# A change to a kernel

A Trainium2 kernel in raw Bass. Each change is traced through the code before it is run; then its result is given, and at the end why.

## The inputs

From the reference program:

~~~python
kernel_name = 'mk_early_fusion_d1_tok_img768_r4_62c36d'
~~~

The reference program's inputs, by name, type and shape:

~~~text
x: float32 [4, 32, 128, 128]
txt: float32 [4, 128, 192]
L0_tok_conv_w: float32 [128, 32, 8, 8]
L0_tok_conv_b: float32 [128]
L0_tok_ln1_g: float32 [2, 128]
L0_tok_ln1_b: float32 [2, 128]
L0_tok_qkv_w: float32 [2, 128, 1536]
L0_tok_out_w: float32 [2, 512, 128]
L0_tok_out_b: float32 [2, 128]
L0_tok_ln2_g: float32 [2, 128]
L0_tok_ln2_b: float32 [2, 128]
L0_tok_ff1_w: float32 [2, 128, 512]
L0_tok_ff1_b: float32 [2, 512]
L0_tok_ff2_w: float32 [2, 512, 128]
L0_tok_ff2_b: float32 [2, 128]
L0_tok_lnf_g: float32 [128]
L0_tok_lnf_b: float32 [128]
L0_tok_head_w: float32 [128, 192]
L0_tok_head_b: float32 [192]
L0_attn_g: float32 [512, 512]
L0_attn_attention_mask: float32 [1, 512]
L0_attn_Wq: float32 [192, 192]
L0_attn_bq: float32 [192]
L0_attn_Wv: float32 [192, 192]
L0_attn_bv: float32 [192]
L0_ffn_norm_scale: float32 [192]
L0_ffn_gate_w: float32 [16, 192]
L0_ffn_gate_b: float32 [16]
L0_ffn_mlp1_w: float32 [16, 768, 192]
L0_ffn_mlp1_b: float32 [16, 768]
L0_ffn_mlp2_w: float32 [16, 192, 384]
L0_ffn_mlp2_b: float32 [16, 192]
~~~

## The kernel

This version passes the check below. Parts that the changes do not touch are left out, as marked.

~~~python
import concourse.bass as bass
from concourse import mybir
from contextlib import ExitStack
import math
P = 128
NB, NPIX, D, KT = 4, 256, 128, 16
NT_IMG = NB * NPIX // P
LAYERS, INNER, HD, MLP = 2, 512, 64, 512
NPAIR = INNER // P
C, NH, DH = 192, 12, 16
NT = 12
KEYB = 12
QS = 1536
CB = C - P
QG = 4
QW = QS // QG
STK = 52
STKW = 68
ROW2 = 64
E, TOPK, FF = 16, 4, 384
BUCKET = QS + P
SPARE = E * BUCKET
MT = (TOPK * QS - E) // P + E
NSPARE = MT - TOPK * NT
COMB = C
TOKEN = C + E
RW = C + E + 1
DUMP = NT * P
LANE = [("conv", 0)]
# ... lines 30 to 32 left out
FIRST_LANE = LANE + [("S0", 0), ("S1", 0), ("S2", 0)]
TEXT_LANE = [("N", 0), ("PT", 0), ("PP", 0)]
def schedule():
    lanes = [(len(LANE) - 5 + i, TEXT_LANE, None, (6 * i + 2, 6 * i + 5)) for i in range(2)]
    lanes += [(b, LANE if b else FIRST_LANE, b, (3 * b, 3 * b + 1)) for b in range(NB)]
    return [(*lane[slot - start], b, tiles) for slot in range(len(LANE) + NB - 1)
            for start, lane, b, tiles in lanes if 0 <= slot - start < len(lane)]
NORMS = ("conv", "C", "D2", "H", "N")
ACC_JOBS = {"conv": 2, "A": 2, "K": 1, "C": 2, "D2": 2, "H": 2, "PP": 2}
ACT_JOBS = {"T": 1, "A": 2, "D1": 2, "PT": 1}
TOK_ACC = sum(ACC_JOBS.get(_s, 0) for _s, *_ in schedule())
def fusion_kernel(nc, patches, conv_w, cols, rows, qkv_w, out_w, ff1_w, ff2_w, head_w, txt,
                  wqv_a, wqv_b, gate_a, gate_b, nscale, w1_a, w1_b, w2, b2, out, xs):
    f32, f16, i32, u32 = mybir.dt.float32, mybir.dt.float16, mybir.dt.int32, mybir.dt.uint32
    ALU, ACT, AX = mybir.AluOpType, mybir.ActivationFunctionType, mybir.AxisListType
    ctx = ExitStack()
    with ctx:
        def sb(name, shape, dt=f32):
            return ctx.enter_context(nc.sbuf_tensor(name, shape, dt))
        def sem(name):
            return ctx.enter_context(nc.semaphore(name))
        ps = ctx.enter_context(nc.psum_tensor("ps", [P, 8 * 512], f32))
        def bank(i):
            return ps[:, i * 512:(i + 1) * 512]
        big = sb("big", [P, E * 2 * 768 + E * 3 * C])
        at = [0]
        def carve(n):
            at[0] += n
            return big[:, at[0] - n:at[0]]
# ... lines 62 to 77 left out
        mid = sb("mid", [P, 8448 + NH * STKW])
# ... lines 79 to 91 left out
        wqva_sb = mid[:, 6144:6528]
        wqvb_sb = mid[0:CB + 1, 6528:6912]
        hnT_both = mid[:, 6912:7424].rearrange("p (s n) -> p s n", s=2)
        hnT = [hnT_both[:, s, :] for s in range(2)]
        h_nrm = [mid[:, 7424 + 192 * i:7616 + 192 * i] for i in range(2)]
        rows_sb = mid[:, 7808:7808 + 5 * D]
        done_e = mid[0:1, 0:MT * E].rearrange("p (j e) -> p j e", j=MT)
        done_t = mid[0:1, MT * E:2 * MT * E].rearrange("p (j e) -> p j e", j=MT)
        over = mid[:, 2 * MT * E:2 * MT * E + E * NT].rearrange("p (e t) -> p e t", e=E)
        ej, sj, rowj, tmpj = [mid[0:1, 2304 + MT * i:2304 + MT * (i + 1)] for i in range(4)]
        combT = mid[0:E, 2560:2560 + NT * P]
        b2_sb = mid[0:E, 4096:4096 + C]
        iota_j = mid[0:1, 8448:8448 + MT]
        edges = mid[:, 8512:8512 + NT]
        xt = [mid[:, 6272 + i * RW:6272 + (i + 1) * RW] for i in range(2)]
        w_all = mid[:, 6720:6720 + MT]
        tok_all = mid[:, 6784:6784 + MT]
        tok_idx = [mid[:, 6848 + i:6849 + i].bitcast(u32) for i in range(2)]
        xtT = [mid[:, 384 + i * 256:640 + i * 256] for i in range(2)]
# ... lines 111 to 120 left out
        ident = sb("ident", [P, P])
        ident16 = sb("ident16", [P, P], f16)
        ones = sb("ones", [P, P])
        tri = sb("tri", [P, P])
        zero_rows = sb("zero_rows", [P, RW])
# ... lines 126 to 129 left out
        token_no = sb("token_no", [P, NT])
        bucket0 = sb("bucket0", [P, E])
# ... lines 132 to 140 left out
        cnt, tiles_e, ends = [qn[:, 16 * i:16 * i + 16] for i in range(3)]
# ... lines 142 to 152 left out
        ej_i, row_i = [o_nrm[0:1, MT * i:MT * (i + 1)].bitcast(i32) for i in range(2)]
        pad0_i = mid[0:1, 8528:8528 + E].bitcast(i32)
# ... lines 155 to 161 left out
        bank_mark = sb("bank_mark", [P, 1])
# ... lines 163 to 169 left out
        slot_e = sb("slot_e", [P, E])
        slot_oh = sb("slot_oh", [P, TOPK, E])
        comb_all = sb("comb_all", [P, NT, E])
# ... lines 173 to 198 left out
        stack_ready, tr_ready, tr_taken = sem("stack_ready"), sem("tr_ready"), sem("tr_taken")
# ... lines 200 to 202 left out
        onrm_ready, h_ready = sem("onrm_ready"), sem("h_ready")
        lmv_ready, lrstd_ready = sem("lmv_ready"), sem("lrstd_ready")
        ms_ready, rms_ready = sem("ms_ready"), sem("rms_ready")
        t_ready, mask_ready, slots_ready, rows_out = (sem("t_ready"), sem("mask_ready"), sem("slots_ready"),
                                                      sem("rows_out"))
        base_ready = sem("base_ready")
        plan_ready = sem("plan_ready")
        cnt_ready = sem("cnt_ready")
        pads_out = sem("pads_out")
        x_in, x_read = [sem("x_in0"), sem("x_in1")], sem("x_read")
        b2_in, xT_ones, x_copied = sem("b2_in"), sem("xT_ones"), sem("x_copied")
        xT_ready = sem("xT_ready")
        h_done, glu_ready, lin_ready, sig_ready = sem("h_done"), sem("glu_ready"), sem("lin_ready"), sem("sig_ready")
# ... lines 216 to 220 left out
        combT_psum, combT_ready = sem("combT_psum"), sem("combT_ready")
        bias_psum, bias_added = sem("bias_psum"), sem("bias_added")
        out_init, plan_consts = sem("out_init"), sem("plan_consts")
        NCONST = 18
        TR7 = 7
        def tr_base(r):
            return r * TR7 + 6
        def held_wait(eng, s, value):
            if not isinstance(value, int):
                value = eng.snap(value)
                eng.wait_ge(consts_ready, NCONST)
            eng.wait_ge(s, value)
        class Chain:
            def __init__(self, eng, s):
                self.eng, self.sem, self.base, self.n = eng, s, 0, 0
            def __call__(self, ins, held=False):
                self.n += 1
                ins.then_inc(self.sem, 1)
                (held_wait if held else type(self.eng).wait_ge)(self.eng, self.sem, self.base + self.n)
            def rebase(self, base):
                self.base, self.n = base, 0
        DVE_STEPS = 22
        POOL_STEPS = 2
        block = ctx.enter_context(nc.Block())
        @block.sync
        def _(sp):
# ... lines 247 to 250 left out
            for dst, src, s in ((rows_sb, rows[:, 0:5 * D].broadcast_to([P, 5 * D]), rows_in), (cols_sb[:], cols, cols_in),
# ... lines 252 to 255 left out
                                (headb_sb, rows[:, 5 * D:5 * D + C].broadcast_to([P, C]), headb_in)):
                sp.dma_start(dst, src).then_inc(s, 16)
            for dst, src in ((wqva_sb, wqv_a), (wqvb_sb, wqv_b), (gatea_sb[:], gate_a), (gateb_sb[:], gate_b),
                             (nscale_sb[:], nscale.broadcast_to([P, C]))):
                sp.dma_start(dst, src).then_inc(small_in, 16)
            for b in range(NB):
                sp.dma_start(h_res[:, 3 * b + 2, :], txt[b]).then_inc(small_in, 16)
            sp.wait_ge(acc_taken, TOK_ACC)
            for e in range(0, E, 4):
                sp.dma_start(w1a_sb[:, e * 768:(e + 4) * 768], w1_a[:, e * 768:(e + 4) * 768]).then_inc(w_in, 16)
                sp.dma_start(w1b_sb[0:CB + 1, e * 768:(e + 4) * 768], w1_b[:, e * 768:(e + 4) * 768]).then_inc(w_in, 16)
                sp.dma_start(w2_sb[:, e * 3 * C:(e + 4) * 3 * C], w2[:, e * 3 * C:(e + 4) * 3 * C]).then_inc(w_in, 16)
            sp.wait_ge(cnt_ready, 1)
            for e in range(E):
                first = sp.value_load(pad0_i[0:1, e:e + 1], min_val=0, max_val=SPARE - 2 * P)
                sp.dma_start(xs[bass.ds(first, 2 * P), :].rearrange("(t p) c -> p t c", p=P),
                             zero_rows[:].unsqueeze(1).broadcast_to([P, 2, RW])).then_inc(pads_out, 16)
            sp.wait_ge(probs_used, NT * KEYB)
            sp.dma_start(b2_sb, b2).then_inc(b2_in, 16)
            sp.wait_ge(rows_out, 16 * (TOPK * NT + 2))
            sp.wait_ge(plan_ready, 1)
            def load_rows(j, r, free=True):
                if free:
                    sp.wait_ge(x_read, j - 1)
                    sp.wait_ge(x_copied, j - 1)
                row = sp.value_load(row_i[0:1, bass.ds(j, 1)], min_val=0, max_val=SPARE + (NSPARE - 1) * P)
                sp.dma_start(xt[r], xs[bass.ds(row, P), :]).then_inc(x_in[r], 16)
            load_rows(0, 0, False)
            load_rows(1, 1, False)
# ... lines 285 to 289 left out
        def _(pool):
# ... lines 291 to 320 left out
            def ln_rstd(i, n):
                pool.wait_ge(mv_ready, i + 1)
                step(nc.gpsimd.tensor_scalar(vps[:, 0:n], mv[:, 0:n, 1], 1e-5, None, ALU.add))
                nc.gpsimd.tensor_tensor(rstd[:, 0:n], vps[:, 0:n], nhalf[:, 0:n], ALU.pow).then_inc(rstd_ready, 1)
            def norm_root(n):
                pool.wait_ge(ss_ready, n + 1)
                nc.gpsimd.tensor_tensor(nrm[:], ss[:], phalf[:, 0:NH], ALU.pow).then_inc(nrm_ready, 1)
# ... lines 328 to 359 left out
            def head_v(n, r):
                nc.gpsimd.tensor_copy(vhead[r][:, :, 0:DH], qv[:, :, bass.ds(n * DH + C, DH)]).then_inc(vhead_ready, 1)
            def route(r, par):
                pool.wait_ge(onrm_ready, r + 1)
                hr = h_res[:, bass.ds(r, 1), :].rearrange("p a c -> p (a c)")
                nc.gpsimd.tensor_tensor(hr, hr, o_nrm[:], ALU.add).then_inc(h_ready, 1)
            def route2(r, par):
                hr = h_res[:, bass.ds(r, 1), :].rearrange("p a c -> p (a c)")
                held_wait(pool, lmv_ready, r + 1)
                step(nc.gpsimd.tensor_scalar(vps[:, 0:1], mv[:, 0, 1:2], 1e-5, None, ALU.add))
                nc.gpsimd.tensor_tensor(rstd[:, 0:1], vps[:, 0:1], nhalf[:, 0:1], ALU.pow).then_inc(lrstd_ready, 1)
                held_wait(pool, ms_ready, r + 1)
                step(nc.gpsimd.tensor_scalar(mse[:], ms[:], 1.0 / C, 1e-5, ALU.mult, ALU.add))
                nc.gpsimd.tensor_tensor(rms[:], mse[:], nhalf[:, 0:1], ALU.pow).then_inc(rms_ready, 1)
                nc.gpsimd.tensor_tensor(hr, hr, ln[:], ALU.add).then_inc(base_ready, 1)
            def scatter(r, par):
                held_wait(pool, gd_ready, r + 1)
                nc.gpsimd.tensor_tensor(wexp[:], euler[:], gd[:], ALU.pow).then_inc(wexp_ready, 1)
                held_wait(pool, slots_ready, r + 1)
                for k in range(TOPK):
                    nc.gpsimd.indirect_dma_start(
                        xs[:, :], bass.IndirectOffsetOnAxis(ap=slot_u[:, k:k + 1], axis=0),
                        t_row[:], None).then_inc(rows_out, 16)
            def pool_head(n, r, par, first, last, prep2=True):
                if not first:
                    route(r, 1 - par)
                if not last:
                    if not first:
                        pool.wait_ge(oacc_ready, n)
                    head_v(n + 1, 1 - par)
                if not first:
                    route2(r, 1 - par)
                if not last and prep2:
                    norm_root(n + 2)
                if not first:
                    scatter(r, 1 - par)
# ... lines 396 to 401 left out
                    pool_head(i * 2 + (1 + p), i * 2 + p, 1 - p, False, False)
                    assert step.n == POOL_STEPS, step.n
            step.rebase(before + 8 * POOL_STEPS)
            pool_head(NT - 3, NT - 4, 1, False, False)
            pool_head(NT - 2, NT - 3, 0, False, False, prep2=False)
            pool.wait_ge(tr_taken, tr_base(NT - 2))
            nc.gpsimd.iota(iota_j, pattern=[[1, MT]], base=0, channel_multiplier=0,
                           allow_small_or_imprecise_dtypes=True).then_inc(plan_consts, 1)
            pool.wait_ge(plan_consts, 1)
            nc.gpsimd.iota(edges, pattern=[[P, NT]], base=0, channel_multiplier=0,
                           allow_small_or_imprecise_dtypes=True).then_inc(plan_consts, 1)
            pool_head(NT - 1, NT - 2, 1, False, True)
            route(NT - 1, 1)
            route2(NT - 1, 1)
            pool.wait_ge(pads_out, 16 * E)
            scatter(NT - 1, 1)
            def expert(j, r, added=None):
                if added is not None:
                    pool.wait_ge(y_out, added * 16)
                    pool.wait_ge(y_psum, added + 1)
                pool.wait_ge(sig_ready, j + 1)
                pool.wait_ge(prod_ready, j + 1)
                nc.gpsimd.tensor_tensor(actv[r], prod[r], sig[r], ALU.mult).then_inc(actv_ready, 1)
            def add_rows(j, r):
                held_wait(pool, y_ready2, j + 1)
                nc.gpsimd.indirect_dma_start(
                    out[:, :], bass.IndirectOffsetOnAxis(ap=tok_idx[r], axis=0), yt[r], None,
                    compute_op=ALU.add).then_inc(y_out, 16)
            expert(0, 0)
            expert(1, 1)
# ... lines 432 to 448 left out
        def _(pe):
            acc, acts, kts = [0], [0], [0]
            def acc_job():
                if acc[0] >= 2:
                    pe.wait_ge(acc_taken, acc[0] - 1)
                acc[0] += 1
                return bank((acc[0] - 1) % 2)
            def act_job():
                if acts[0] >= 2:
                    pe.wait_ge(act_taken, acts[0] - 1)
                acts[0] += 1
                return bank(2 + (acts[0] - 1) % 2)
            b7 = bank(7)
            b7h = bank(7).bitcast(f16)
            def stacks(g, n, job):
                if not isinstance(job, int) or job:
                    pe.wait_ge(tr_taken, job)
                if g == 0:
                    pe.wait_ge(stack_ready, n + 1)
                for s in range(8):
                    k = 8 * g + s
                    src = key_tok[:, k, :] if k < NH else qry_tok[:, k - NH, :]
                    last = nc.tensor.transpose(b7h[0:STKW, s * P:(s + 1) * P], src, ident16[:])
                last.then_inc(tr_ready, 1)
# ... lines 473 to 627 left out
            SETS = [ps[:, 0:QS], ps[:, QS:2 * QS]]
            oacc = bank(6)
            def scores(n_par, kb, s):
                if s is not None:
                    pe.wait_ge(probs_ready, s)
                for c, keys, qrys, row in ((0, keysT, qrysT, 0), (1, keysT2, qrysT2, ROW2), (2, keysT, qrysT, 0)):
                    last = nc.tensor.matmul(SETS[kb % 2][:, c * 512:(c + 1) * 512], keys[n_par][:, kb * P:(kb + 1) * P],
                                            qrys[n_par][:, c * 512:(c + 1) * 512], start=True, stop=True,
                                            tile_position=(row, 0))
                last.then_inc(scores_ready, 1)
            def weighted(n, par, kb):
                if kb == 0:
                    pe.wait_ge(vhead_ready, n + 1)
                    pe.wait_ge(oacc_ready, n)
                pe.wait_ge(probs_ready, n * KEYB + (kb + 1))
                for g in range(QG):
                    last = nc.tensor.matmul(oacc[32 * g:32 * g + 32, 0:QW], vhead[par][:, kb, :],
                                            probs[kb % 3][:, g * QW:(g + 1) * QW], start=(kb == 0),
                                            stop=(kb == KEYB - 1), tile_position=(0, 32 * g))
                last.then_inc(probs_used, 1)
            def out_transpose(r, job):
                pe.wait_ge(tr_taken, job)
                pe.wait_ge(oacc_ready, r + 1)
                for c in range(3):
                    last = nc.tensor.transpose(b7[:, c * P:(c + 1) * P], o_acc[:, c * P:(c + 1) * P], ident[:])
                last.then_inc(tr_ready, 1)
            def t_transpose(r, par, job):
                pe.wait_ge(tr_taken, job)
                pe.wait_ge(t_ready, r + 1)
                nc.tensor.transpose(b7[:, 0:P], t_row[:, 0:P], ident[:])
                nc.tensor.transpose(b7[0:CB, P:2 * P], t_row[:, P:C], ident[:]).then_inc(tr_ready, 1)
            def logits(job):
                pe.wait_ge(tr_taken, job)
                nc.tensor.matmul(b7[:, 0:E], tT[:, 0:P], gatea_sb[:], start=True, stop=False)
                nc.tensor.matmul(b7[:, 0:E], tT[0:CB + 1, P:2 * P], gateb_sb[:], start=False, stop=True).then_inc(tr_ready, 1)
            def ranks(r, job):
                pe.wait_ge(tr_taken, job)
                pe.wait_ge(mask_ready, r + 1)
                nc.tensor.matmul(b7[:, 0:E], tri[:], mask[:], start=True, stop=False)
                nc.tensor.matmul(b7[:, 0:E], ones[:], seen[:], start=False, stop=True).then_inc(tr_ready, 1)
            def counts(tiles, job):
                pe.wait_ge(tr_taken, job)
                pe.wait_ge(slots_ready, tiles)
                nc.tensor.matmul(b7[:, 0:E], ones[:], seen[:], start=True, stop=True).then_inc(tr_ready, 1)
            def pe_head(n, r, par, first, last):
                base = 3 if first else tr_base(r)
                for kb in range(KEYB):
                    if kb + 2 < KEYB:
                        scores(par, kb + 2, n * KEYB + (kb + 1))
                    elif not last:
                        if kb + 2 == KEYB:
                            pe.wait_ge(tr_taken, base + (3 if first else 4))
                        scores(1 - par, kb + 2 - KEYB, n * KEYB + (kb + 1))
                    weighted(n, par, kb)
                    if first:
                        if kb in (5, 7, 9):
                            stacks((kb - 5) // 2, n + 1, base + (kb - 5) // 2)
                    elif not last:
                        if kb == 1: out_transpose(r, base)
                        if kb == 2: stacks(0, n + 1, base + 1)
                        if kb == 4: stacks(1, n + 1, base + 2)
                        if kb == 5: stacks(2, n + 1, base + 3)
                        if kb == 7: t_transpose(r, 1 - par, base + 4)
                        if kb == 8: logits(base + 5)
                        if kb == 10: ranks(r, base + 6)
                    else:
                        if kb == 1: out_transpose(r, base)
                        if kb == 4: t_transpose(r, 1 - par, base + 1)
                        if kb == 5: logits(base + 2)
                        if kb == 6: ranks(r, base + 3)
                        if kb == 7: counts(NT - 1, base + 4)
            pe.wait_ge(acc_taken, TOK_ACC)
            pe.wait_ge(tr_taken, 3)
            scores(0, 0, None)
            scores(0, 1, None)
            pe_head(0, None, 0, True, False)
            with pe.Fori(0, 4) as i:
                for p in (0, 1):
                    pe_head(i * 2 + (1 + p), i * 2 + p, 1 - p, False, False)
            pe_head(NT - 3, NT - 4, 1, False, False)
            pe_head(NT - 2, NT - 3, 0, False, False)
            pe_head(NT - 1, NT - 2, 1, False, True)
            base = tr_base(NT - 2) + 5
            out_transpose(NT - 1, base)
            t_transpose(NT - 1, 1, base + 1)
            logits(base + 2)
            ranks(NT - 1, base + 3)
            counts(NT, base + 4)
            for t in range(NT):
                last = nc.tensor.transpose(ps[0:E, t * P:(t + 1) * P], comb_all[:, t, :], ident[:])
            last.then_inc(combT_psum, 1)
            pe.wait_ge(combT_ready, 1)
            pe.wait_ge(b2_in, 16)
            for t in range(NT):
                o = bank(t // 2)[:, (t % 2) * C:(t % 2) * C + C]
                nc.tensor.matmul(o, combT[:, t * P:(t + 1) * P], b2_sb, start=True, stop=True).then_inc(bias_psum, 1)
            pe.wait_ge(w_in, 16 * 12)
            pe.wait_ge(plan_ready, 1)
            pe.wait_ge(tr_taken, base + 5)
            pe.wait_ge(bias_added, NT // 2)
            def x_transpose(j, r, n_loaded):
                pe.wait_ge(x_in[r], n_loaded)
                o = bank(7 * r)
                nc.tensor.transpose(o[:, 0:P], xt[r][:, 0:P], ident[:])
                nc.tensor.transpose(o[0:CB, P:2 * P], xt[r][:, P:C], ident[:]).then_inc(x_read, 1)
            def mlp1(j, r, wait=True):
                ex = pe.value_load(ej_i[0:1, bass.ds(j, 1)], min_val=0, max_val=E - 1)
                pe.wait_ge(xT_ready, j + 1)
                if wait:
                    pe.wait_ge(lin_ready, j - 1)
                for half in range(2):
                    o = bank(1 + 2 * half + r)[:, 0:FF]
                    nc.tensor.matmul(o, xtT[r][:, 0:P], w1a_sb[:, bass.ds(ex * 768 + half * FF, FF)], start=True, stop=False)
                    nc.tensor.matmul(o, xtT[r][0:CB + 1, P:2 * P], w1b_sb[0:CB + 1, bass.ds(ex * 768 + half * FF, FF)],
                                     start=False, stop=True).then_inc(h_done, 1)
            def act_transpose(j, r, wait=True):
                pe.wait_ge(actv_ready, j + 1)
                if wait:
                    pe.wait_ge(aT_ready, j)
                for c in range(3):
                    last = nc.tensor.transpose(bank(5)[:, c * P:(c + 1) * P], actv[r][:, c * P:(c + 1) * P], ident[:])
                last.then_inc(aT_psum, 1)
            def mlp2(j, r, wait=True):
                ex = pe.value_load(ej_i[0:1, bass.ds(j, 1)], min_val=0, max_val=E - 1)
                pe.wait_ge(aT_ready, j + 1)
                if wait:
                    pe.wait_ge(y_sb, j)
                for c in range(3):
                    last = nc.tensor.matmul(bank(6)[:, 0:C], actT[r][:, c * P:(c + 1) * P],
                                            w2_sb[:, bass.ds((ex * 3 + c) * C, C)], start=(c == 0), stop=(c == 2))
                last.then_inc(y_psum, 1)
# ... lines 759 to 797 left out
        def _(act):
            acts = [0]
            def act_job():
                acts[0] += 1
                act.wait_ge(act_ready, acts[0])
                return bank(2 + (acts[0] - 1) % 2)
            act.wait_ge(cols_in, 16)
            kts, trks, acc, half = 0, 0, 0, {}
            for stage, l, b, tiles in schedule():
# ... lines 807 to 841 left out
                if stage == "PT":
                    src = act_job().rearrange("p (s n) -> p s n", s=2)
                    nc.scalar.activation(hnT_both[:, :, 0:P], src[:, :, 0:P], ACT.Identity)
                    nc.scalar.activation(hnT_both[0:CB, :, P:2 * P], src[0:CB, :, P:2 * P], ACT.Identity).then_inc(act_taken, 1)
                acc += ACC_JOBS.get(stage, 0)
            SETS = [ps[:, 0:QS], ps[:, QS:2 * QS]]
            def act_head(n):
                for kb in range(KEYB):
                    act.wait_ge(scores_ready, n * KEYB + (kb + 1))
                    if not isinstance(n, int) or n * KEYB + kb >= 3:
                        act.wait_ge(probs_used, n * KEYB + kb - 2)
                    nc.scalar.activation(probs[kb % 3], SETS[kb % 2], ACT.Exp, scale=0.5).then_inc(probs_ready, 1)
                    if kb == 0 and not (isinstance(n, int) and n == 0):
                        sums_copy(n)
            def sums_copy(n):
                act.wait_ge(probs_used, n * KEYB)
                nc.scalar.activation(o_acc[:], bank(6)[:, 0:QW], ACT.Identity).then_inc(oacc_ready, 1)
            act_head(0)
            with act.Fori(1, NT) as i:
                act_head(i)
            sums_copy(NT)
            act.wait_ge(combT_psum, 1)
            nc.scalar.activation(combT, ps[0:E, 0:NT * P], ACT.Identity).then_inc(combT_ready, 1)
            act.wait_ge(plan_ready, 1)
            def x_copy(j, r):
                ex = act.value_load(ej_i[0:1, bass.ds(j, 1)], min_val=0, max_val=E - 1)
                act.wait_ge(x_read, j + 1)
                o = bank(7 * r)
                nc.scalar.activation(xtT[r][:, 0:P], o[:, 0:P], ACT.Identity)
                nc.scalar.activation(xtT[r][0:CB, P:2 * P], o[0:CB, P:2 * P], ACT.Identity).then_inc(xT_ready, 1)
                nc.scalar.activation(w_all[:, bass.ds(j, 1)], xt[r][:, bass.ds(ex + COMB, 1)], ACT.Identity)
                nc.scalar.activation(tok_all[:, bass.ds(j, 1)], xt[r][:, TOKEN:RW].bitcast(u32),
                                     ACT.Identity).then_inc(x_copied, 1)
            def sigmoid(j, r):
                act.wait_ge(glu_ready, j + 1)
                nc.scalar.activation(sig[r], glu[r], ACT.Sigmoid, scale=1.702).then_inc(sig_ready, 1)
            def y_tile(j, r, wait=True):
                act.wait_ge(y_psum, j + 1)
                if wait:
                    act.wait_ge(y_out, j * 16 - 16)
                act.wait_ge(x_copied, j + 1)
                nc.scalar.activation(yt[r], bank(6)[:, 0:C], ACT.Identity, scale=w_all[:, bass.ds(j, 1)]).then_inc(y_sb, 1)
                nc.scalar.activation(tok_idx[r], tok_all[:, bass.ds(j, 1)], ACT.Identity).then_inc(y_ready2, 1)
# ... lines 885 to 915 left out
        def _(dve):
            step = Chain(dve, dve_step)
            acc, lns = [0], [0]
            def acc_job():
                acc[0] += 1
                dve.wait_ge(acc_ready, acc[0])
                return bank((acc[0] - 1) % 2)
# ... lines 923 to 935 left out
            def image_norm(b):
                layer_norm([x_res[:, 2 * b + s, :] for s in range(2)], [x_nrm[:, 2 * b + s, :] for s in range(2)])
            b7 = bank(7)
            b7h = bank(7).bitcast(f16)
            def heads(ap):
                return ap.rearrange("p (h d) -> p h d", h=NH)
            def per_head(ap):
                return ap.unsqueeze(2).broadcast_to([P, NH, DH])
            def prep_squares(n):
                qh = qv[:, bass.ds(n, 1), 0:C].rearrange("p a c -> p (a c)")
                step(nc.vector.tensor_tensor(sq[:], qh, qh, ALU.mult))
                nc.vector.reduce_sum(ss[:], heads(sq[:]), AX.X).then_inc(ss_ready, 1)
# ... lines 948 to 967 left out
                def heads_of(t, order):
                    return t[par].rearrange(order, h=NH)
# ... lines 970 to 1073 left out
            def output(r, job):
                dve.wait_ge(tr_ready, job + 1)
                src = b7[:, 0:QW].rearrange("p (c g d) -> p c g d", c=3, g=QG)
                step(nc.vector.reciprocal(o_rec[:].unsqueeze(3), src[:, :, :, 16:17]))
                dst = o_nrm[:].rearrange("p (g c d) -> p c g d", g=QG, c=3)
                nc.vector.tensor_tensor(dst, src[:, :, :, 0:DH], o_rec[:].unsqueeze(3).broadcast_to([P, 3, QG, DH]),
                                        ALU.mult).then_inc(onrm_ready, 1)
                nc.vector.tensor_copy(bank_mark[:], ones[:, 0:1]).then_inc(tr_taken, 1)
            def norm_stats(r, par):
                hr = h_res[:, bass.ds(r, 1), :].rearrange("p a c -> p (a c)")
                dve.wait_ge(h_ready, r + 1)
                step(nc.vector.bn_stats(stat[:, 0, :], hr))
                nc.vector.memset(bank_mark[:], 0.0)
                nc.vector.bn_aggr(mv[:, 0, :], stat[:, 0, :]).then_inc(lmv_ready, 1)
            def norm_square(r, par):
                hr = h_res[:, bass.ds(r, 1), :].rearrange("p a c -> p (a c)")
                dve.wait_ge(lrstd_ready, r + 1)
                dve.wait_ge(lmv_ready, r + 1)
                step(nc.vector.tensor_scalar(ln[:], hr, mv[:, 0, 0:1], rstd[:, 0:1], ALU.subtract, ALU.mult))
                step(nc.vector.tensor_tensor(sq[:], ln[:], ln[:], ALU.mult))
                nc.vector.reduce_sum(ms[:], sq[:], AX.X).then_inc(ms_ready, 1)
            def norm_rows(r, par):
                dve.wait_ge(rms_ready, r + 1)
                dve.wait_ge(rows_out, r * (16 * TOPK) + 32)
                nc.vector.scalar_tensor_tensor(t_row[:, 0:C], ln[:], rms[:], nscale_sb[:], ALU.mult,
                                               ALU.mult).then_inc(t_ready, 1)
                nc.vector.tensor_copy(t_row[:, TOKEN:RW].bitcast(u32), token_no[:, bass.ds(r, 1)])
            def tT_copy(job):
                dve.wait_ge(tr_ready, job + 1)
                nc.vector.tensor_copy(tT[:, 0:P], b7[:, 0:P])
                nc.vector.tensor_copy(tT[0:CB, P:2 * P], b7[0:CB, P:2 * P]).then_inc(tr_taken, 1)
            def choose(r, job):
                dve.wait_ge(tr_ready, job + 1)
                nc.vector.tensor_copy(logit[:], b7[:, 0:E]).then_inc(tr_taken, 1)
                held_wait(dve, tr_taken, job + 1)
                step(nc.vector.max(top8[:], logit[:]))
                nc.vector.tensor_scalar(gd[:], top8[:, 0:TOPK], top8[:, 0:1], None, ALU.subtract).then_inc(gd_ready, 1)
                step(nc.vector.max_index(top_i[:], top8[:], logit[:]))
                step(nc.vector.tensor_copy(top_f[:], top_i[:, 0:TOPK]))
                step(nc.vector.tensor_tensor(onehot[:], iota_e[:].unsqueeze(1).broadcast_to([P, TOPK, E]),
                                             top_f[:].unsqueeze(2).broadcast_to([P, TOPK, E]), ALU.is_equal))
                nc.vector.reduce_sum(mask[:], onehot[:].rearrange("p k e -> p e k"), AX.X).then_inc(mask_ready, 1)
            def place(r, par, job):
                dve.wait_ge(tr_ready, job + 1)
                nc.vector.tensor_tensor(slot_e[:], b7[:, 0:E], bucket0[:], ALU.add).then_inc(tr_taken, 1)
                dve.wait_ge(tr_taken, job + 1)
                step(nc.vector.tensor_tensor(slot_oh[:], onehot[:], slot_e[:].unsqueeze(1).broadcast_to([P, TOPK, E]), ALU.mult))
                step(nc.vector.tensor_tensor(seen[:], seen[:], mask[:], ALU.add))
                step(nc.vector.reduce_sum(slot_f[:], slot_oh[:], AX.X))
                nc.vector.tensor_copy(slot_u[:], slot_f[:]).then_inc(slots_ready, 1)
            def weigh(r):
                comb = comb_all[:, bass.ds(r, 1), :].rearrange("p a e -> p (a e)")
                dve.wait_ge(wexp_ready, r + 1)
                nc.vector.tensor_tensor(slot_oh[:], onehot[:], wexp[:].unsqueeze(2).broadcast_to([P, TOPK, E]), ALU.mult)
                step(nc.vector.reduce_sum(wsum[:], wexp[:], AX.X))
                nc.vector.reduce_sum(slot_e[:], slot_oh[:].rearrange("p k e -> p e k"), AX.X)
                step(nc.vector.reciprocal(wrec[:], wsum[:]))
                nc.vector.tensor_scalar(t_row[:, COMB:TOKEN], slot_e[:], wrec[:], None, ALU.mult)
                step(nc.vector.tensor_scalar(comb, slot_e[:], wrec[:], None, ALU.mult))
            def dve_head(n, r, par, first, last, prep2=True):
                base = 3 if first else tr_base(r)
                if not first:
                    output(r, base)
                if first:
                    for g in range(3):
                        stack_copy(g, 1 - par, base + g)
                elif not last:
                    stack_copy(0, 1 - par, base + 1)
                    norm_stats(r, 1 - par)
                    stack_copy(1, 1 - par, base + 2)
                    norm_square(r, 1 - par)
                    stack_copy(2, 1 - par, base + 3)
                    norm_rows(r, 1 - par)
                    if prep2:
                        prep_squares(n + 2)
                    tT_copy(base + 4)
                    choose(r, base + 5)
                    weigh(r)
                    place(r, 1 - par, base + 6)
                else:
                    norm_stats(r, 1 - par)
                    norm_square(r, 1 - par)
                    norm_rows(r, 1 - par)
                    tT_copy(base + 1)
                    choose(r, base + 2)
                    weigh(r)
                    place(r, 1 - par, base + 3)
                    dve.wait_ge(slots_ready, NT - 1)
                    dve.wait_ge(tr_ready, base + 5)
                    nc.vector.tensor_tensor(slot_e[:], b7[:, 0:E], bucket0[:], ALU.add).then_inc(tr_taken, 1)
                    dve.wait_ge(tr_taken, base + 5)
                    nc.vector.tensor_copy(pad0_i, slot_e[0:1, :]).then_inc(cnt_ready, 1)
                if first:
                    prep_squares(n + 2)
                if not last and prep2:
                    prep(n + 2)
            dve_head(0, None, 0, True, False)
            before = step.n
# ... lines 1172 to 1187 left out
            weigh(NT - 1)
            place(NT - 1, 1, base + 3)
            dve.wait_ge(slots_ready, NT)
            dve.wait_ge(tr_ready, base + 5)
            nc.vector.tensor_copy(cnt, b7[:, 0:E]).then_inc(tr_taken, 1)
            dve.wait_ge(tr_taken, base + 5)
            dve.wait_ge(plan_consts, 2)
            step(nc.vector.tensor_tensor(over, cnt.unsqueeze(2).broadcast_to([P, E, NT]),
                                         edges.unsqueeze(1).broadcast_to([P, E, NT]), ALU.is_gt))
            step(nc.vector.reduce_sum(tiles_e, over, AX.X))
            step(nc.vector.tensor_tensor_scan(ends, ones[:, 0:E], tiles_e, 0.0, ALU.mult, ALU.add))
            step(nc.vector.tensor_tensor(done_e, ends[0:1, :].unsqueeze(1).broadcast_to([1, MT, E]),
                                         iota_j.unsqueeze(2).broadcast_to([1, MT, E]), ALU.is_le))
            step(nc.vector.reduce_sum(ej, done_e, AX.X))
            step(nc.vector.tensor_tensor(done_t, done_e, tiles_e[0:1, :].unsqueeze(1).broadcast_to([1, MT, E]), ALU.mult))
            step(nc.vector.reduce_sum(sj, done_t, AX.X))
            step(nc.vector.tensor_tensor(tmpj, iota_j, sj, ALU.subtract))
            step(nc.vector.tensor_scalar(rowj, ej, float(BUCKET), None, ALU.mult))
            step(nc.vector.scalar_tensor_tensor(row_i, tmpj, float(P), rowj, ALU.mult, ALU.add))
            nc.vector.tensor_scalar(ej_i, ej, float(E - 1), None, ALU.min).then_inc(plan_ready, 1)
            dve.wait_ge(base_ready, NT)
            for t in range(0, NT, 2):
                dve.wait_ge(bias_psum, t + 2)
                pair = h_res[:, t:t + 2, :].rearrange("p t c -> p (t c)")
                nc.vector.tensor_tensor(pair, pair, bank(t // 2)[:, 0:2 * C], ALU.add).then_inc(bias_added, 1)
            for r in range(2):
                nc.vector.memset(xtT[r][CB:CB + 1, P:2 * P], 1.0).then_inc(xT_ones, 1)
            def clip(j, r):
                dve.wait_ge(h_done, j * 2 + 1)
                if not isinstance(j, int) or j >= 2:
                    dve.wait_ge(actv_ready, j - 1)
                nc.vector.tensor_scalar(glu[r], bank(1 + r)[:, 0:FF], 7.0, None, ALU.min).then_inc(glu_ready, 1)
                dve.wait_ge(h_done, j * 2 + 2)
                nc.vector.tensor_scalar(lin[r], bank(3 + r)[:, 0:FF], -7.0, 7.0, ALU.max, ALU.min).then_inc(lin_ready, 1)
                dve.wait_ge(lin_ready, j + 1)
                nc.vector.scalar_tensor_tensor(prod[r], lin[r], 1.0, glu[r], ALU.add, ALU.mult).then_inc(prod_ready, 1)
            def actT_copy(j, r):
                dve.wait_ge(aT_psum, j + 1)
                nc.vector.tensor_copy(actT[r], bank(5)[:, 0:FF]).then_inc(aT_ready, 1)
# ... lines 1227 to 1241 left out
def kernel(**inputs):
# ... lines 1243 to 1248 left out
    def fold(w, k):
        return cc(np.moveaxis(w.reshape((k, 128) + w.shape[1:]), 0, 1))
# ... lines 1251 to 1280 left out
    args = [nc.dram_tensor(n, v.shape, mybir.dt.from_np(v.dtype), kind="ExternalInput").ap() for n, v in arrays.items()]
    f32 = mybir.dt.float32
    out = nc.dram_tensor("out", (DUMP + P, C), f32, kind="ExternalOutput").ap()
    xs = nc.dram_tensor("expert_in", (SPARE + NSPARE * P, RW), f32, kind="Internal").ap()
# ... lines 1285 to 1288 left out
~~~

## The check

Each version is built for the chip and then run in the instruction-level simulator with its race detector on. The run must end, and the outputs must be finite and agree with the reference within bounds. A version can fail by a data race, a semaphore race, a deadlock, NaN or inf, wrong values, a read of memory that it has not written, or a refusal by the build. The simulator fills memory that was never written with NaN and refuses most reads of bytes that still belong to an earlier tile.

## Change 1, to the kernel above

~~~diff
--- before.py
+++ after.py
@@ -19,6 +19,7 @@
 ROW2 = 64
 E, TOPK, FF = 16, 4, 384
 BUCKET = QS + P
+BIAS_BANK = (3, 4, 5, 0, 1, 2)
 SPARE = E * BUCKET
 MT = (TOPK * QS - E) // P + E
 NSPARE = MT - TOPK * NT
@@ -95,13 +96,12 @@
         hnT = [hnT_both[:, s, :] for s in range(2)]
         h_nrm = [mid[:, 7424 + 192 * i:7616 + 192 * i] for i in range(2)]
         rows_sb = mid[:, 7808:7808 + 5 * D]
-        done_e = mid[0:1, 0:MT * E].rearrange("p (j e) -> p j e", j=MT)
-        done_t = mid[0:1, MT * E:2 * MT * E].rearrange("p (j e) -> p j e", j=MT)
-        over = mid[:, 2 * MT * E:2 * MT * E + E * NT].rearrange("p (e t) -> p e t", e=E)
-        ej, sj, rowj, tmpj = [mid[0:1, 2304 + MT * i:2304 + MT * (i + 1)] for i in range(4)]
+        done_e, done_t = [mid[:, E * i:E * (i + 1)] for i in range(2)]
+        over = mid[:, 128:128 + E * NT].rearrange("p (e t) -> p e t", e=E)
+        ej, sj, rowj, tmpj = [mid[:, 64 + i:65 + i] for i in range(4)]
+        plan_cols = mid[:, 72:74]
         combT = mid[0:E, 2560:2560 + NT * P]
         b2_sb = mid[0:E, 4096:4096 + C]
-        iota_j = mid[0:1, 8448:8448 + MT]
         edges = mid[:, 8512:8512 + NT]
         xt = [mid[:, 6272 + i * RW:6272 + (i + 1) * RW] for i in range(2)]
         w_all = mid[:, 6720:6720 + MT]
@@ -206,7 +206,7 @@
         t_ready, mask_ready, slots_ready, rows_out = (sem("t_ready"), sem("mask_ready"), sem("slots_ready"),
                                                       sem("rows_out"))
         base_ready = sem("base_ready")
-        plan_ready = sem("plan_ready")
+        plan_cols_ready, plan_ready = sem("plan_cols_ready"), sem("plan_ready")
         cnt_ready = sem("cnt_ready")
         pads_out = sem("pads_out")
         x_in, x_read = [sem("x_in0"), sem("x_in1")], sem("x_read")
@@ -267,9 +267,9 @@
                 sp.dma_start(w2_sb[:, e * 3 * C:(e + 4) * 3 * C], w2[:, e * 3 * C:(e + 4) * 3 * C]).then_inc(w_in, 16)
             sp.wait_ge(cnt_ready, 1)
             for e in range(E):
-                first = sp.value_load(pad0_i[0:1, e:e + 1], min_val=0, max_val=SPARE - 2 * P)
-                sp.dma_start(xs[bass.ds(first, 2 * P), :].rearrange("(t p) c -> p t c", p=P),
-                             zero_rows[:].unsqueeze(1).broadcast_to([P, 2, RW])).then_inc(pads_out, 16)
+                first = sp.value_load(pad0_i[0:1, e:e + 1], min_val=0, max_val=SPARE - 3 * P)
+                sp.dma_start(xs[bass.ds(first, 3 * P), :].rearrange("(t p) c -> p t c", p=P),
+                             zero_rows[:].unsqueeze(1).broadcast_to([P, 3, RW])).then_inc(pads_out, 16)
             sp.wait_ge(probs_used, NT * KEYB)
             sp.dma_start(b2_sb, b2).then_inc(b2_in, 16)
             sp.wait_ge(rows_out, 16 * (TOPK * NT + 2))
@@ -375,6 +375,8 @@
             def scatter(r, par):
                 held_wait(pool, gd_ready, r + 1)
                 nc.gpsimd.tensor_tensor(wexp[:], euler[:], gd[:], ALU.pow).then_inc(wexp_ready, 1)
+                if isinstance(r, int) and r >= NT - 2:
+                    pool.wait_ge(pads_out, 16 * E)
                 held_wait(pool, slots_ready, r + 1)
                 for k in range(TOPK):
                     nc.gpsimd.indirect_dma_start(
@@ -405,15 +407,11 @@
             pool_head(NT - 3, NT - 4, 1, False, False)
             pool_head(NT - 2, NT - 3, 0, False, False, prep2=False)
             pool.wait_ge(tr_taken, tr_base(NT - 2))
-            nc.gpsimd.iota(iota_j, pattern=[[1, MT]], base=0, channel_multiplier=0,
-                           allow_small_or_imprecise_dtypes=True).then_inc(plan_consts, 1)
-            pool.wait_ge(plan_consts, 1)
             nc.gpsimd.iota(edges, pattern=[[P, NT]], base=0, channel_multiplier=0,
                            allow_small_or_imprecise_dtypes=True).then_inc(plan_consts, 1)
             pool_head(NT - 1, NT - 2, 1, False, True)
             route(NT - 1, 1)
             route2(NT - 1, 1)
-            pool.wait_ge(pads_out, 16 * E)
             scatter(NT - 1, 1)
             def expert(j, r, added=None):
                 if added is not None:
@@ -669,8 +667,8 @@
                 pe.wait_ge(tr_taken, job)
                 pe.wait_ge(slots_ready, tiles)
                 nc.tensor.matmul(b7[:, 0:E], ones[:], seen[:], start=True, stop=True).then_inc(tr_ready, 1)
-            def pe_head(n, r, par, first, last):
-                base = 3 if first else tr_base(r)
+            def pe_head(n, r, par, first, last, count=False):
+                base = 3 if first else tr_base(r) + last
                 for kb in range(KEYB):
                     if kb + 2 < KEYB:
                         scores(par, kb + 2, n * KEYB + (kb + 1))
@@ -690,12 +688,12 @@
                         if kb == 7: t_transpose(r, 1 - par, base + 4)
                         if kb == 8: logits(base + 5)
                         if kb == 10: ranks(r, base + 6)
+                        if kb == 11 and count: counts(n, base + 7)
                     else:
                         if kb == 1: out_transpose(r, base)
                         if kb == 4: t_transpose(r, 1 - par, base + 1)
                         if kb == 5: logits(base + 2)
                         if kb == 6: ranks(r, base + 3)
-                        if kb == 7: counts(NT - 1, base + 4)
             pe.wait_ge(acc_taken, TOK_ACC)
             pe.wait_ge(tr_taken, 3)
             scores(0, 0, None)
@@ -705,25 +703,39 @@
                 for p in (0, 1):
                     pe_head(i * 2 + (1 + p), i * 2 + p, 1 - p, False, False)
             pe_head(NT - 3, NT - 4, 1, False, False)
-            pe_head(NT - 2, NT - 3, 0, False, False)
+            pe_head(NT - 2, NT - 3, 0, False, False, count=True)
             pe_head(NT - 1, NT - 2, 1, False, True)
             base = tr_base(NT - 2) + 5
             out_transpose(NT - 1, base)
+            for t in range(NT - 1):
+                last = nc.tensor.transpose(ps[0:E, t * P:(t + 1) * P], comb_all[:, t, :], ident[:])
+            last.then_inc(combT_psum, 1)
             t_transpose(NT - 1, 1, base + 1)
             logits(base + 2)
             ranks(NT - 1, base + 3)
             counts(NT, base + 4)
-            for t in range(NT):
-                last = nc.tensor.transpose(ps[0:E, t * P:(t + 1) * P], comb_all[:, t, :], ident[:])
-            last.then_inc(combT_psum, 1)
             pe.wait_ge(combT_ready, 1)
+            nc.tensor.transpose(ps[0:E, (NT - 1) * P:NT * P], comb_all[:, NT - 1, :], ident[:]).then_inc(combT_psum, 1)
+            def weighted_bias(pair):
+                if pair == 3:
+                    pe.wait_ge(combT_ready, 2)
+                for s in range(2):
+                    t = 2 * pair + s
+                    last = nc.tensor.matmul(bank(BIAS_BANK[pair])[:, s * C:s * C + C], combT[:, t * P:(t + 1) * P], b2_sb,
+                                            start=True, stop=True)
+                last.then_inc(bias_psum, 1)
             pe.wait_ge(b2_in, 16)
-            for t in range(NT):
-                o = bank(t // 2)[:, (t % 2) * C:(t % 2) * C + C]
-                nc.tensor.matmul(o, combT[:, t * P:(t + 1) * P], b2_sb, start=True, stop=True).then_inc(bias_psum, 1)
+            weighted_bias(0)
+            pe.wait_ge(tr_taken, base + 5)
+            pe.wait_ge(plan_cols_ready, 1)
+            for c in range(2):
+                last = nc.tensor.matmul(b7[0:1, c * P:(c + 1) * P], plan_cols[:, c:c + 1], ident[:], start=True, stop=True)
+            last.then_inc(tr_ready, 1)
+            for pair in range(1, NT // 2):
+                weighted_bias(pair)
             pe.wait_ge(w_in, 16 * 12)
             pe.wait_ge(plan_ready, 1)
-            pe.wait_ge(tr_taken, base + 5)
+            pe.wait_ge(tr_taken, base + 6)
             pe.wait_ge(bias_added, NT // 2)
             def x_transpose(j, r, n_loaded):
                 pe.wait_ge(x_in[r], n_loaded)
@@ -860,8 +872,9 @@
             with act.Fori(1, NT) as i:
                 act_head(i)
             sums_copy(NT)
-            act.wait_ge(combT_psum, 1)
-            nc.scalar.activation(combT, ps[0:E, 0:NT * P], ACT.Identity).then_inc(combT_ready, 1)
+            for i, cols_ in enumerate((slice(0, (NT - 1) * P), slice((NT - 1) * P, NT * P))):
+                act.wait_ge(combT_psum, i + 1)
+                nc.scalar.activation(combT[:, cols_], ps[0:E, cols_], ACT.Identity).then_inc(combT_ready, 1)
             act.wait_ge(plan_ready, 1)
             def x_copy(j, r):
                 ex = act.value_load(ej_i[0:1, bass.ds(j, 1)], min_val=0, max_val=E - 1)
@@ -1131,7 +1144,7 @@
                 nc.vector.tensor_scalar(t_row[:, COMB:TOKEN], slot_e[:], wrec[:], None, ALU.mult)
                 step(nc.vector.tensor_scalar(comb, slot_e[:], wrec[:], None, ALU.mult))
             def dve_head(n, r, par, first, last, prep2=True):
-                base = 3 if first else tr_base(r)
+                base = 3 if first else tr_base(r) + last
                 if not first:
                     output(r, base)
                 if first:
@@ -1150,6 +1163,12 @@
                     choose(r, base + 5)
                     weigh(r)
                     place(r, 1 - par, base + 6)
+                    if not prep2:
+                        dve.wait_ge(slots_ready, NT - 2)
+                        dve.wait_ge(tr_ready, base + 8)
+                        nc.vector.tensor_tensor(slot_e[:], b7[:, 0:E], bucket0[:], ALU.add).then_inc(tr_taken, 1)
+                        dve.wait_ge(tr_taken, base + 8)
+                        nc.vector.tensor_copy(pad0_i, slot_e[0:1, :]).then_inc(cnt_ready, 1)
                 else:
                     norm_stats(r, 1 - par)
                     norm_square(r, 1 - par)
@@ -1158,11 +1177,6 @@
                     choose(r, base + 2)
                     weigh(r)
                     place(r, 1 - par, base + 3)
-                    dve.wait_ge(slots_ready, NT - 1)
-                    dve.wait_ge(tr_ready, base + 5)
-                    nc.vector.tensor_tensor(slot_e[:], b7[:, 0:E], bucket0[:], ALU.add).then_inc(tr_taken, 1)
-                    dve.wait_ge(tr_taken, base + 5)
-                    nc.vector.tensor_copy(pad0_i, slot_e[0:1, :]).then_inc(cnt_ready, 1)
                 if first:
                     prep_squares(n + 2)
                 if not last and prep2:
@@ -1191,25 +1205,30 @@
             dve.wait_ge(tr_ready, base + 5)
             nc.vector.tensor_copy(cnt, b7[:, 0:E]).then_inc(tr_taken, 1)
             dve.wait_ge(tr_taken, base + 5)
-            dve.wait_ge(plan_consts, 2)
+            dve.wait_ge(plan_consts, 1)
             step(nc.vector.tensor_tensor(over, cnt.unsqueeze(2).broadcast_to([P, E, NT]),
                                          edges.unsqueeze(1).broadcast_to([P, E, NT]), ALU.is_gt))
             step(nc.vector.reduce_sum(tiles_e, over, AX.X))
             step(nc.vector.tensor_tensor_scan(ends, ones[:, 0:E], tiles_e, 0.0, ALU.mult, ALU.add))
-            step(nc.vector.tensor_tensor(done_e, ends[0:1, :].unsqueeze(1).broadcast_to([1, MT, E]),
-                                         iota_j.unsqueeze(2).broadcast_to([1, MT, E]), ALU.is_le))
+            step(nc.vector.tensor_scalar(done_e, ends, token_no[:, 0:1], None, ALU.is_le))
             step(nc.vector.reduce_sum(ej, done_e, AX.X))
-            step(nc.vector.tensor_tensor(done_t, done_e, tiles_e[0:1, :].unsqueeze(1).broadcast_to([1, MT, E]), ALU.mult))
+            step(nc.vector.tensor_tensor(done_t, done_e, tiles_e, ALU.mult))
             step(nc.vector.reduce_sum(sj, done_t, AX.X))
-            step(nc.vector.tensor_tensor(tmpj, iota_j, sj, ALU.subtract))
+            step(nc.vector.tensor_tensor(tmpj, token_no[:, 0:1], sj, ALU.subtract))
             step(nc.vector.tensor_scalar(rowj, ej, float(BUCKET), None, ALU.mult))
-            step(nc.vector.scalar_tensor_tensor(row_i, tmpj, float(P), rowj, ALU.mult, ALU.add))
-            nc.vector.tensor_scalar(ej_i, ej, float(E - 1), None, ALU.min).then_inc(plan_ready, 1)
+            nc.vector.tensor_scalar(plan_cols[:, 0:1], ej, float(E - 1), None, ALU.min)
+            nc.vector.scalar_tensor_tensor(plan_cols[:, 1:2], tmpj, float(P), rowj, ALU.mult,
+                                           ALU.add).then_inc(plan_cols_ready, 1)
+            dve.wait_ge(tr_ready, base + 6)
+            nc.vector.tensor_copy(ej_i, b7[0:1, 0:MT])
+            nc.vector.tensor_copy(row_i, b7[0:1, P:P + MT]).then_inc(tr_taken, 1)
+            dve.wait_ge(tr_taken, base + 6)
+            nc.vector.tensor_copy(bank_mark[:], ones[:, 0:1]).then_inc(plan_ready, 1)
             dve.wait_ge(base_ready, NT)
             for t in range(0, NT, 2):
-                dve.wait_ge(bias_psum, t + 2)
+                dve.wait_ge(bias_psum, t // 2 + 1)
                 pair = h_res[:, t:t + 2, :].rearrange("p t c -> p (t c)")
-                nc.vector.tensor_tensor(pair, pair, bank(t // 2)[:, 0:2 * C], ALU.add).then_inc(bias_added, 1)
+                nc.vector.tensor_tensor(pair, pair, bank(BIAS_BANK[t // 2])[:, 0:2 * C], ALU.add).then_inc(bias_added, 1)
             for r in range(2):
                 nc.vector.memset(xtT[r][CB:CB + 1, P:2 * P], 1.0).then_inc(xT_ones, 1)
             def clip(j, r):
~~~

### Trace

1. Hunks in order.
   - `BIAS_BANK` (3,4,5,0,1,2) is new.
   - The plan scratch in `mid` changes from one partition with MT entries to a column per partition: done 0:32, four columns at 64:68, `plan_cols` 72:74, `over` 128:320. `iota_j` goes.
   - `plan_cols_ready` is new.
   - SP pads three tiles per expert instead of two.
   - `scatter` waits on `pads_out` from r = 10. The `iota_j` write goes.
   - PE counts in head 10 instead of head 11, and the head-11 base gets +1.
   - The combT transposes split 11 + 1, bias works by pair, and a plan matmul goes to bank 7.
   - ACT copies combT in two parts.
   - DVE moves the count, builds the plan per partition, and reads it back from bank 7.

2. Are the pad bounds right? BUCKET = 1536 + 128 = 1664 and SPARE = 26624. The count now covers tiles 0 to 9, at most 1280 per expert, and 1280 + 384 = 1664 ends exactly at the bucket. The largest `first` is 15*1664 + 1280 = 26240 = SPARE - 3P. Tiles 10 and 11 add at most 256 rows, and rounding up to 128 adds at most 127, so 383 < 384 rows are needed. The range covers every row that is later loaded.

3. Can a pad overwrite a real row? Pads start at the count after tile 9. Scatters up to r = 9 write below it. `if isinstance(r, int) and r >= NT - 2` catches r = 10 (`pool_head(NT - 1, NT - 2, ...)`) and r = 11, both Python ints. Both wait for 256 = 16*16, all sixteen pad DMAs. Final loads wait for all `rows_out`, which follow those waits.

4. Bank 7 numbers. tr_base(9) = 69. Head 10 runs jobs 69 (out), 70, 71, 72 (stacks), 73, 74, 75 (ranks), then `counts(n, base + 7)` at 76. PE waits `tr_taken` 76, which `place` gives; `tr_ready` becomes 77. DVE waits base + 8 = 77, then makes `tr_taken` 77. Head 11 has base 76 + 1 = 77: out 77, t 78, logits 79, ranks 80, ending at 81. The tail base is tr_base(10) + 5 = 81: out 81, t 82, logits 83, ranks 84, counts 85, plan 86. The plan matmul waits `tr_taken` 86, DVE waits `tr_ready` 87, and `x_transpose` waits `tr_taken` 87. All agree. Lines 1172 to 1187, which hold the DVE tail calls, are left out.

5. Does the head-10 count see ten tiles? `counts` with n = 10 waits `slots_ready` 10. In `place(9)` the add into `seen` is stepped before that increment. The next write of `seen` is in place(10), after PE's later ranks(10). Does PE deadlock at kb 11? `place(9)` needs ranks(9), issued at kb 10, and `weigh(9)` needs `wexp`, which Pool issues before its slot wait. Pool's `oacc_ready` 10 comes from ACT at kb 0. No edge leads back to PE's later work.

6. `pad0_i` at `mid` 8528 is now written one head sooner. Pool's old wait of 76 before writing neighbouring columns suggests key-stack storage there. The last stacks, for head 11, are transposed in head 10 at jobs 70 to 72, and DVE has copied them before `place(9)`. With `prep2=False` nothing is prepared after it. `edges` at 8512:8524 does not meet it. SP's `cnt_ready` wait follows the write, and `slot_e` is read only after the `tr_taken` wait.

7. Is comb_all complete for the early transposes? They need tiles 0 to 10. `out_transpose(NT - 1, 81)` waits `tr_taken` 81, given by place(10) after weigh(10), whose comb write is stepped. Tile 11 is transposed after `counts(NT)`, which waits `slots_ready` 12, after weigh(11). Banks 0 to 2 are free of ACT because out_transpose also waits `oacc_ready` 12, after the final Exp.

8. Bank collisions in the tail. The eleven transposes fill columns 0:1408. ACT reads them while PE uses bank 7. The twelfth writes bank 2 only after `combT_ready` 1. While ACT reads bank 2 again, PE writes bank 3, then 7, 4 and 5. Pair 3 goes to bank 0 after `combT_ready` 2, and pairs 4 and 5 follow. Pairs 0 to 2 need combT columns 0:768, held by the first copy. DVE waits `t // 2 + 1` against one increment per pair, and reads the same `BIAS_BANK`. The Trainium skill's PSUM page says to guard by bank × quadrant; these waits do.

9. combT is written sooner, while tile 11 is still being routed. Could `mid` 2560:4096 still be live? The declarations in lines 79 to 91 are left out. PE has finished all attention by then, and the `b2_sb` DMA into the adjoining columns already ran on just the last `probs_used`. No printed tail buffer lies in that range; the visible plan scratch ends at 320 and `xtT` starts at 384.

10. Plan values. MT = 47 + 16 = 63 ≤ 128 partitions. The all-ones matmul gives every partition the counts, so `ends` is valid on 128 rows. `token_no[:, 0:1]` must be p. It is f32 and supplies the output row for tile 0, with DUMP = NT*P, so column 0 is naturally p; its initialising line is left out. Partition j gets the number of ends ≤ j, the tiles before it, and the row. For j = 0, 30 and 62 this is the old formula. Partitions 63 to 127 hold finite values that are not copied.

11. The plan matmul: a stationary [128,1] against `ident` puts column value j at bank 7 column j. Rows are multiples of 128 (BUCKET = 13*128) and at most about 270*128, so few significant bits are at stake. Both parts use `start=True`, do not accumulate, and occupy disjoint columns. PSUM reads at f32 with i32 SBUF output are legal for VectorE. Are both `plan_cols` columns written? The increment is on the second of two instructions on a strict FIFO engine, and `ej`, `tmpj` and `rowj` were stepped before. `plan_ready` comes after the wait on `tr_taken` 87, so `ej_i` and `row_i` are ready.

12. A cycle at the tail? PE's plan matmul needs `b2_in`. SP issues that after the pads and `probs_used` 144, neither depending on the plan. It needs `combT_ready` 1 from ACT, which waits for `plan_ready` only after both combT copies; PE posts the twelfth transpose before the plan matmul. DVE waits for the plan before adding bias, while PE reaches all bias matmuls without needing `bias_added`. `plan_consts` now gets one increment and DVE waits for 1.

13. Weighing: no fault is found. The riskiest new access is the earlier pad DMA against the last two scatters, closed by `pool.wait_ge(pads_out, 16 * E)` at r ≥ 10 and the 383 < 384 count. What remains is the early combT storage and the contents of `token_no`. The forecast is a pass.

Verdict before the run: it passes the check (chance of passing: 85 in 100).

### Result

The version passed the check.

## Why change 1 passed

A near version failed with a data race:

~~~text
PsumBankConflict: PSUM bank conflict (core 0): PE WRITE(ps) and the earlier Activation READ(ps) both use PSUM bank 2, partitions 0-31, and nothing orders them: the earlier instruction is Activation instruction #301 and engine PE is only synchronized with Activation instructions through #300.
Prior Instruction I-4292 : ACT Activation wait:S[combT_psum]>=1 out=[dt.float32@mid_set+2560:[[9264, 16], [1, 1408]]] in=[dt.float32@ps_set:[[4096, 16], [1, 1408]], 0, 1, 0] func=ActivationFunctionType.Identity  update:S[combT_ready]++1
[cut]
~~~

From that version to this one:

~~~diff
--- before.py
+++ after.py
@@ -715,4 +715,5 @@
             ranks(NT - 1, base + 3)
             counts(NT, base + 4)
+            pe.wait_ge(combT_ready, 1)
             nc.tensor.transpose(ps[0:E, (NT - 1) * P:NT * P], comb_all[:, NT - 1, :], ident[:]).then_inc(combT_psum, 1)
             def weighted_bias(pair):
@@ -724,5 +725,4 @@
                                             start=True, stop=True)
                 last.then_inc(bias_psum, 1)
-            pe.wait_ge(combT_ready, 1)
             pe.wait_ge(b2_in, 16)
             weighted_bias(0)
~~~

The easiest place to break is PSUM bank 2 in the tail. Each bank holds 512 fp32 columns, so the first eleven transposes fill columns 0:1408 and end inside bank 2. The twelfth writes 1408:1536, also in bank 2 and on partitions 0-15, while ACT may still be copying the first part. The columns are disjoint, but the Trainium skill's PSUM page puts the conflict at bank × 32-partition quadrant.

`pe.wait_ge(combT_ready, 1)` stands directly before the twelfth transpose and makes PE wait for that copy to complete. The near version had the same wait after the transpose, before `b2_in`. Its message names the pair: the PE write and ACT's read of `[1, 1408]`, instruction #301, with PE synchronized only through #300. The `tr_taken` waits of `t_transpose` through `counts` come from DVE and order nothing against that copy.

The second copy reads bank 2 while PE uses banks 3, 7, 4 and 5. Banks 0, 1 and 2 are reused only after `pe.wait_ge(combT_ready, 2)`. The code gives the order, the skill page and the message the granularity. The near version on a chip: not run. By the page, overlapping accesses raise `PSUM_COLLISION`.

The trace in hindsight. The forecast was right. Step 8 decided it: it named the twelfth transpose, bank 2 and `combT_ready` 1, which is the line the near version had too late.

Step 11 has a false bound, "at most about 270*128". The copied rows reach at most 26624 + 14*128 = 28416 = 222*128, and partition 127 can reach 208 + 79 = 287 times 128. Both remain exact in fp32, so its conclusion stands.

Steps 6, 9 and 10 rested partly on left-out lines: the key-stack layout, earlier users of the combT columns, and the initial value of `token_no`. The pass settles these for the simulator's run. The 383 < 384 padding count stands on the code's arithmetic.

To carry over. When a batch of PSUM writes is split so that another engine copies the first part early, check whether the later part shares a bank and quadrant with that copy, and whether the wait on the copy stands before the later write.
